# Decoder layer with gated linear attention, cross attention and routed experts

A Trainium2 kernel in raw Bass, and a series of changes to it. Each change is traced through the code, then its result is given.

The kernel is generated by Python: `Lane.do` appends an instruction to one engine's queue and returns a mark, the engine's semaphore with its count, and later work on other queues waits for such marks. Generators for the stages are interleaved by `weave`, and every queue is emitted once at the end. SBUF is reused through `carve`, which hands out words of the areas `early` and `late` by phase; `Ring` keeps the marks that the next user of a buffer must wait for, and four PSUM banks are lent out by `take`. Expert weights are split into bf16 high and low parts inside the area they were loaded into. Routed tokens then pass tile by tile through `tile_x`, `tile_h` and the output stage into `ys`, from which `finish` gathers them for the final normalization.

## The inputs

The reference program's inputs, by name, type and shape:

~~~text
x: float32 [8, 256, 256]
ctx_1024: float32 [8, 77, 256]
mask_1x1xSxS2_if1: int32 [1, 1, 256, 77]
L0_attn_wq: float32 [256, 256]
L0_attn_nq: float32 [256]
L0_attn_wk: float32 [256, 256]
L0_attn_nk: float32 [256]
L0_attn_wv: float32 [512, 256]
L0_attn_nv: float32 [256]
L0_attn_wg: float32 [512, 256]
L0_attn_ng: float32 [256]
L0_attn_wgk1: float32 [16, 256]
L0_attn_ngk1: float32 [256]
L0_attn_wgk2: float32 [256, 16]
L0_attn_bgk2: float32 [256]
L0_attn_ngk2: float32 [16]
L0_attn_wo: float32 [256, 512]
L0_attn_no: float32 [512]
L0_xattn_W_q: float32 [256, 256]
L0_xattn_b_q: float32 [256]
L0_xattn_W_k: float32 [256, 256]
L0_xattn_b_k: float32 [256]
L0_xattn_W_v: float32 [256, 256]
L0_xattn_b_v: float32 [256]
L0_xattn_W_o: float32 [256, 256]
L0_xattn_b_o: float32 [256]
L0_ffn_gate_w: float32 [8, 256]
L0_ffn_gate_bias: float32 [8]
L0_ffn_w1: float32 [8, 512, 256]
L0_ffn_w2: float32 [8, 256, 512]
L0_ffn_w3: float32 [8, 512, 256]
L0_ffn_sw1: float32 [512, 256]
L0_ffn_sw2: float32 [256, 512]
L0_ffn_sw3: float32 [512, 256]
~~~

## The kernel

This version passes the check below. Parts that the changes do not touch are left out, as marked.

~~~python
import itertools
from contextlib import ExitStack
import numpy as np
import concourse.bass as bass
from concourse import mybir
F32 = mybir.dt.float32
BF16 = mybir.dt.bfloat16
I32 = mybir.dt.int32
ALU = mybir.AluOpType
ACT = mybir.ActivationFunctionType
AX = mybir.AxisListType
P = 128
ROUND = 12582912.0
DMA_BYTES_US = 190e3
HOP_US = 0.1
NEXT = "next"
LEVELS = [1, 2, 4, 8, 16, 32, 64]
class Lane:
    ends = {}
    latest = dma_end = 0.0
    def __init__(self, sem, us):
        self.sem, self.count, self.queue, self.met = sem, 0, [], {}
        self.us, self.clock = us, 0.0
    def wait(self, *marks):
        for m in marks:
            if m is None:
                continue
            sem, value = m
            self.clock = max(self.clock, Lane.ends.get((sem.num, value), 0.0))
            if value > self.met.get(sem.num, 0):
                self.met[sem.num] = value
                self.queue.append(lambda e, sem=sem, value=value: e.wait_ge(sem, value))
    def do(self, make, after=(), signal=True, us=None):
        self.wait(*after)
        self.clock += us or self.us
        if not signal:
            self.queue.append(make)
            return None
        self.count += 1
        self.queue.append(lambda e: make(e).then_inc(self.sem, 1))
        Lane.ends[self.sem.num, self.count] = Lane.latest = self.clock + HOP_US
        return (self.sem, self.count)
    def dma(self, make, sem, after=()):
        self.wait(*after)
        self.queue.append(lambda e: make(e).then_inc(sem, 16))
    def last(self):
        return (self.sem, self.count) if self.count else None
class Ring:
    def __init__(self, bufs):
        self.bufs, self.marks, self.released = bufs, [()] * len(bufs), [-1] * len(bufs)
    def buf(self, i):
        return self.bufs[i % len(self.bufs)]
    def free(self, i):
        assert i < len(self.bufs) or self.released[i % len(self.bufs)] == i - len(self.bufs), "taken before its readers are known"
        return self.marks[i % len(self.bufs)]
    def release(self, i, *marks):
        self.marks[i % len(self.bufs)], self.released[i % len(self.bufs)] = marks, i
def decoder_layer(nc, t, out):
    B, L, D = t["x"].shape
    NT = L // P
    TILES = B * NT
    DC = D // P
    DV = t["wvT"].shape[1]
    VC = DV // P
    R = t["wgk1T"].shape[1]
    HEADS = 4
    DK = D // HEADS
    DVH = DV // HEADS
    S2 = t["ctxT"].shape[1] // B
    XH = 16
    XD = D // XH
    HB = XH // 4
    E, F = t["w1T"].shape[0], t["w1T"].shape[2]
    FC = F // P
    NORMS = 5
    JQ, JK, JV, JR, JG = range(NORMS)
    assert DK == 64 and NT == 2 and DC == 2 and HB * S2 <= 512
    with ExitStack() as ctx:
        def sb(name, shape, dt=F32):
            return ctx.enter_context(nc.sbuf_tensor(name, shape, dt))
        EARLY, LATE = 29696, 16256
        early = sb("early", [P, EARLY])
        late = sb("late", [P, LATE])
        place = {"attention": [early, 0], "weights": [early, 0], "prepare": [late, 0], "cross": [late, 0],
                 "experts": [late, 0], "final": [early, 0]}
        place["cross2"] = [late, 10432]
        place["masks"] = [early, EARLY - 8 * P]
        def carve(phase, shape, dt=F32):
            words = int(np.prod(shape[1:])) * {BF16: 2, mybir.dt.int8: 1}.get(dt, 4) // 4
            area, a = place[phase]
            place[phase][1] += words
            assert a + words <= area.shape[1] and phase, (phase, a + words)
            v = area[0:shape[0], a:a + words]
            v = v.bitcast(dt) if dt != F32 else v
            names = "abcd"[:len(shape) - 1]
            if len(shape) > 2:
                v = v.rearrange(f"p ({' '.join(names)}) -> p {' '.join(names)}", **dict(zip(names, shape[1:])))
            return v
        def sem(name):
            return ctx.enter_context(nc.semaphore(name))
        pe, act, dve, pool, sp = (Lane(sem(f"{n}_done"), us) for n, us in (("pe", 0.2), ("act", 0.35), ("dve", 0.28), ("pool", 1.2), ("sp", 0.1)))
        Lane.ends.clear()
        Lane.latest = Lane.dma_end = 0.0
        loads = {}
        def load(dst, src, name, lane=None):
            if name not in loads:
                loads[name] = [sem(f"ld_{name}"), 0]
            loads[name][1] += 16
            lane = lane or sp
            Lane.dma_end = max(Lane.dma_end, lane.clock) + int(np.prod(dst.shape)) * 4 / DMA_BYTES_US
            Lane.ends[loads[name][0].num, loads[name][1]] = Lane.dma_end + 2
            lane.dma(lambda e: e.dma_start(dst, src), loads[name][0])
        def loaded(name):
            return tuple(loads[name])
        def bcast(ap, n):
            a = ap.unsqueeze(1)
            return a.to_broadcast([a.shape[0], n] + list(a.shape[2:]))
        banks = [ctx.enter_context(nc.psum_tensor(f"bank{i}", [P, 512], F32)) for i in range(8)]
        class Work:
            idle = [(n, ()) for n in range(4, 8)]
            def release(self, n, *marks):
                self.idle.append((n, marks))
        work = Work()
        def take():
            n, marks = work.idle.pop(0)
            return n, banks[n], marks
        def spare():
            return len(work.idle) > 1
        x = sb("x", [P, TILES, D])
        ident = sb("ident", [P, P])
        ident_bf = sb("ident_bf", [P, P], BF16)
        ones = sb("ones", [P, P])
        level_mask = carve("attention", [P, 6, P], mybir.dt.int8)
        level_mask_raw = carve("masks", [P, 6, P], I32)
# ... lines 135 to 187 left out
        NTT = (2 * TILES * P + (P - 1) * E) // P
        xs = nc.dram_tensor("x_slots", (NTT * P, D), F32, kind="Internal").ap()
        ys = nc.dram_tensor("y_slots", (NTT * P, D), F32, kind="Internal").ap()
# ... lines 191 to 201 left out
        order = ["wqT", "wkT", "wvT", "wgk1T", "wgT", "woT"]
        def raw(name, buf):
            a, c, w = col[name]
            return buf[:, a:a + c * w]
# ... lines 206 to 218 left out
        for j, n in enumerate(order + ["wgk2"]):
# ... lines 220 to 225 left out
            m1 = dve.do(lambda e, a=tmp: e.tensor_scalar(a, a, -1.0, ROUND, ALU.max, ALU.add), after=[m1])
            w_int_ok = dve.do(lambda e, a=(dst, tmp): e.tensor_scalar(a[0], a[1], ROUND, None, ALU.subtract), after=[m1])
        def w_chunk(name, c, a, b):
            at, _, w = col[name]
            return w_int[:, at + c * w + a:at + c * w + b]
        def rsqrt(v, tmp, out, ready):
            m = act.do(lambda e: e.activation(tmp, v, ACT.Ln), after=[ready])
            m = act.do(lambda e: e.activation(out, tmp, ACT.Exp, scale=-0.5), after=[m])
            yield
            m = dve.do(lambda e: e.tensor_tensor(tmp, out, out, ALU.mult), after=[m])
            m = dve.do(lambda e: e.tensor_tensor(tmp, tmp, v, ALU.mult), after=[m])
            m = dve.do(lambda e: e.tensor_scalar(tmp, tmp, -0.5, 1.5, ALU.mult, ALU.add), after=[m])
            return dve.do(lambda e: e.tensor_tensor(out, out, tmp, ALU.mult), after=[m])
        def ring(name, shape, n=2, dt=F32, phase=None):
            if phase:
                return Ring([carve(phase, shape, dt) for _ in range(n)])
            return Ring([sb(f"{name}{i}", shape, dt) for i in range(n)])
        def abreast(gens):
            gens = list(gens)
            while gens:
                gens = [g for g in gens if next(g, "end") != "end"]
                yield
        xn_r = ring("xn", [P, NORMS, NT * D], 1, phase="attention")
        st_r = ring("st", [P, 64], 3)
        xi_r = ring("xi", [P, NORMS, NT * D], 1, BF16, phase="attention")
        xT_r = ring("xT", [P, NORMS, DC, L], 1, BF16, phase="attention")
        sq_r = ring("sq", [P, D], 2, BF16, phase="attention")
        q_r = ring("q", [P, DC, L], phase="attention")
        k_r = ring("k", [P, DC, L], phase="attention")
        gk_r = ring("gk", [P, DC, L], phase="attention")
        v_r = ring("v", [P, NT, DV], 3, phase="attention")
        sg_r = ring("sg", [P, NT, DV], 3, phase="attention")
        ge_r = ring("ge", [P, DV], 2, phase="attention")
        z_r = ring("z", [P, NT, R], phase="attention")
        zw_r = ring("zw", [P, NT, R], phase="attention")
        zT_r = ring("zT", [R, L], phase="attention")
        S = {}
        def A1(b):
            xb = x[:, b * NT:(b + 1) * NT, :].rearrange("p i d -> p (i d)")
            xn, st, xi, xT = xn_r.buf(b), st_r.buf(b), xi_r.buf(b), xT_r.buf(b)
            m_xn = []
            for j in range(NORMS):
                m_xn.append(pool.do(lambda e, j=j: e.tensor_tensor(xn[:, j].rearrange("p (i d) -> p i d", i=NT), x[:, b * NT:(b + 1) * NT, :], bcast(norm_w[:, j], NT), ALU.mult),
                                    after=[loaded(f"x{b}"), loaded("norm"), *xn_r.free(b)], us=1.1))
                yield
            for i in range(NT):
                n = b * NT + i
                act.wait(*sq_r.free(n), *st_r.free(b))
                m = act.do(lambda e, i=i, n=n: e.activation(sq_r.buf(n)[:], x[:, n, :], ACT.Square, accum_out=st[:, i:i + 1]),
                           after=[loaded(f"x{b}")])
                sq_r.release(n, m)
            yield
# ... lines 278 to 346 left out
            def project(name, j, m_in):
                n, bank, free = take()
                for e_ in range(DC):
                    for c_ in range(DC):
                        m = pe.do(lambda e, e_=e_, c_=c_, bank=bank: e.matmul(bank[:, e_ * L:(e_ + 1) * L], w_chunk(name, c_, e_ * P, (e_ + 1) * P),
                                                                              xT[:, j, c_, :], start=c_ == 0, stop=c_ == DC - 1),
                                  after=[*free, m_in], signal=e_ == DC - 1 and c_ == DC - 1)
                return n, bank[:].rearrange("p (c l) -> p c l", c=DC), m
# ... lines 355 to 385 left out
            for i in range(NT):
                n, bank, free = take()
                for c_ in range(DC):
                    m = pe.do(lambda e, i=i, c_=c_, bank=bank: e.matmul(bank[:], xT[:, JV, c_, i * P:(i + 1) * P], w_chunk("wvT", c_, 0, DV), start=c_ == 0, stop=c_ == DC - 1),
                              after=[*free, copied[1]], signal=c_ == DC - 1)
                if spare():
                    yield
                mv = act.do(lambda e, i=i, bank=bank: e.activation(v[:, i, :], bank[:], ACT.Copy, scale=st[:, 40 + i:41 + i]), after=[m, scales, *v_r.free(b)])
                work.release(n, mv)
                yield
            for i in range(NT):
                n, bank, free = take()
                for c_ in range(DC):
                    m = pe.do(lambda e, i=i, c_=c_, bank=bank: e.matmul(bank[:], xT[:, JG, c_, i * P:(i + 1) * P], w_chunk("wgT", c_, 0, DV), start=c_ == 0, stop=c_ == DC - 1),
                              after=[*free, copied[2]], signal=c_ == DC - 1)
                u_ = b * NT + i
                ge = ge_r.buf(u_)
                if spare():
                    yield
                m1 = act.do(lambda e, i=i, bank=bank, ge=ge: e.activation(ge[:], bank[:], ACT.Exp, scale=st[:, 42 + i:43 + i]), after=[m, scales, *ge_r.free(u_)])
                m1 = act.do(lambda e, ge=ge: e.activation(ge[:], ge[:], ACT.Ln, bias=1.0), after=[m1])
                m1 = act.do(lambda e, ge=ge: e.activation(ge[:], ge[:], ACT.Exp, scale=-1.0), after=[m1])
                if spare():
                    yield
                mg = dve.do(lambda e, i=i, bank=bank, ge=ge: e.scalar_tensor_tensor(sg[:, i, :], bank[:], st[:, 30 + 2 * JG + i:31 + 2 * JG + i], ge[:], ALU.mult, ALU.mult),
                            after=[m1, m, scales, *sg_r.free(b)])
                ge_r.release(u_, mg)
                work.release(n, mg)
                yield
            n, bank, free = take()
            for i in range(NT):
                m = pe.do(lambda e, i=i, bank=bank: e.transpose(bank[0:R, i * P:(i + 1) * P], zw[:, i, :], ident[:]), after=[m_zw, *free], signal=i == NT - 1)
            z_r.release(b, m_zw)
            zw_r.release(b, m)
            if spare():
                yield
            mc = act.do(lambda e, bank=bank: e.activation(zT[:], bank[0:R, 0:L], ACT.Copy), after=[m, *zT_r.free(b)])
            work.release(n, mc)
            yield
            n, bank, free = take()
            for c_ in range(DC):
                m = pe.do(lambda e, c_=c_, bank=bank: e.matmul(bank[:, c_ * L:(c_ + 1) * L], wgk2_int[:, c_ * P:(c_ + 1) * P], zT[:], start=True, stop=True),
                          after=[mc, *free], signal=c_ == DC - 1)
            zT_r.release(b, m)
            xT_r.release(b, m)
            gk = gk_r.buf(b)
            if spare():
                yield
            mgk = act.do(lambda e, bank=bank: e.activation(gk[:], bank[:].rearrange("p (c l) -> p c l", c=DC), ACT.Copy), after=[m, *gk_r.free(b)])
            work.release(n, mgk)
            S[b] = dict(q=mq, k=mk, v=mv, g=mg, gk=mgk, scales=scales)
        gate_r = ring("gate", [P, DC, L], 2, phase="attention")
        Q_r = ring("Q", [P, DC, L], phase="attention")
        tot_r = ring("tot", [P, DC, L], 1, phase="attention")
        A_bufs = [carve("attention", [P, 2, DC, NT, P]) for _ in range(2)]
        A_r = Ring(A_bufs)
        Aoff_r = ring("Aoff", [P, 2, DC, P], 2, phase="attention")
        a_zero = []
        for a in A_bufs:
            a_zero.append(pool.do(lambda e, a=a: e.memset(a[:], 0.0)))
        level_banks = Ring([(banks[0], banks[1]), (banks[2], banks[3])])
        level_n = [0]
        def A2(b):
            q, k, gk, gate, Q, tot = (r.buf(b) for r in (q_r, k_r, gk_r, gate_r, Q_r, tot_r))
            ga = Q
            for c in range(DC):
                m = act.do(lambda e, c=c: e.activation(ga[:, c, :], gk[:, c, :], ACT.Abs, bias=bgk2[:, c:c + 1]), after=[S[b]["gk"], loaded("attn"), *Q_r.free(b)])
                yield
                mm = dve.do(lambda e, c=c: e.tensor_scalar(gk[:, c, :], gk[:, c, :], bgk2[:, c:c + 1], 0.0, ALU.add, ALU.min), after=[m])
            yield
            m = act.do(lambda e: e.activation(ga[:], ga[:], ACT.Exp, scale=-1.0), after=[m])
            m = act.do(lambda e: e.activation(ga[:], ga[:], ACT.Ln, bias=1.0), after=[m])
            yield
            m = dve.do(lambda e: e.tensor_tensor(gk[:], gk[:], ga[:], ALU.subtract), after=[m, mm])
            m_ga = m
            yield
            m_gate = act.do(lambda e: e.activation(gate[:], gk[:], ACT.Exp, scale=1.0 / 16.0), after=[m, *gate_r.free(b)])
            gk_r.release(b, m_gate)
            yield
            mQ = [dve.do(lambda e, c=c: e.tensor_tensor(Q[:, c, :], q[:, c, :], gate[:, c, :], ALU.mult), after=[m_gate, m_ga, S[b]["q"]]) for c in range(DC)]
            mK = [S[b]["k"]] * DC
            mT = [m_gate] * DC
            yield NEXT
            A, Aoff = A_r.buf(b), Aoff_r.buf(b)
            A_free = [*A_r.free(b), a_zero[b % 2]]
            m_A = [[], []]
            for lev, h in enumerate([0] + LEVELS):
                n = level_n[0]
                level_n[0] += 1
                pair = level_banks.buf(n)
                heads = [bank[:].rearrange("p (c i t) -> p c i t", c=DC, i=NT) for bank in pair]
                queries = q if h == 0 else Q
                hs = h if h >= 32 else P
                blocks = [(s0, s0 + h) for s0 in range(0, P, 2 * h)] if h >= 32 else [(0, 0)]
                m_sc = []
                def products(c):
                    pe.wait(*level_banks.free(n), mQ[c], mK[c], S[b]["q"])
                    for i, (s0, t0), hd in itertools.product(range(NT), blocks, range(2)):
                        r0 = hd * DK
                        m = pe.do(lambda e, r0=r0, hd=hd, i=i, s0=s0, t0=t0, hs=hs, heads=heads, queries=queries: e.matmul(
                            heads[hd][s0:s0 + hs, c, i, t0:t0 + hs],
                            k[r0:r0 + DK, c, i * P + s0:i * P + s0 + hs], queries[r0:r0 + DK, c, i * P + t0:i * P + t0 + hs],
                            start=True, stop=True), signal=(i, s0, hd) == (NT - 1, blocks[-1][0], 1), us=0.22 * hs / P)
                    m_sc.append(m)
                def double(c):
                    if not h:
                        return
                    v2 = lambda buf: buf[:, c, :].rearrange("p (n two w) -> p n two w", two=2, w=h)
                    nb = L // (2 * h)
                    at_h = L - 2 * L // h
                    T = gate[:, c, :] if h == 1 else tot[:, c, at_h:at_h + 2 * nb]
                    T = T.rearrange("p (n two) -> p n two", two=2)
                    Qv, Kv = v2(Q), v2(k)
                    mK[c] = pool.do(lambda e, h=h: e.tensor_tensor(Kv[:, :, 0], Kv[:, :, 0], T[:, :, 1:2].to_broadcast([P, nb, h]), ALU.mult), after=[m_sc[c], mT[c]], us=0.38)
                    mQ[c] = dve.do(lambda e, h=h: e.tensor_tensor(Qv[:, :, 1], Qv[:, :, 1], T[:, :, 0:1].to_broadcast([P, nb, h]), ALU.mult), after=[m_sc[c], mT[c]], us=0.2)
                    if h < 64:
                        mT[c] = dve.do(lambda e: e.tensor_tensor(tot[:, c, L - 2 * nb:L - nb], T[:, :, 0], T[:, :, 1], ALU.mult),
                                       after=[mT[c], *tot_r.free(b)], us=0.12)
                products(0)
                yield
                double(0)
                products(1)
                yield
                double(1)
                for hd in range(2):
                    if h < 32:
                        mc = dve.do(lambda e, hd=hd, heads=heads, lev=lev: e.copy_predicated(
                            A[:, hd], bcast(bcast(level_mask[:, lev, :], NT), DC), heads[hd]), after=[*m_sc, mask_ok, *A_free, *m_A[hd]], us=0.6)
                        m_A[hd] = [mc]
                    else:
                        for s0, t0 in blocks:
                            mc = act.do(lambda e, hd=hd, s0=s0, t0=t0, h=h, heads=heads: e.activation(
                                A[s0:s0 + h, hd, :, :, t0:t0 + h], heads[hd][s0:s0 + h, :, :, t0:t0 + h], ACT.Copy), after=[*m_sc, *m_A[hd]], us=0.3)
                level_banks.release(n, mc)
                yield
            n = level_n[0]
            level_n[0] += 1
            pair = level_banks.buf(n)
            pe.wait(*level_banks.free(n), *mQ, *mK)
            for c in range(DC):
                for hd in range(2):
                    r0 = hd * DK
                    m = pe.do(lambda e, hd=hd, r0=r0, c=c, pair=pair: e.matmul(pair[hd][:, c * P:(c + 1) * P], k[r0:r0 + DK, c, 0:P], Q[r0:r0 + DK, c, P:2 * P], start=True, stop=True),
                              signal=hd * c == 1)
            yield
            for hd in range(2):
# ... lines 532 to 543 left out
        st3_r = ring("st3", [P, 32], 2)
        def layer_norm(dst, src, st, ready):
            m = dve.do(lambda e: e.bn_stats(st[:, 0:6], src), after=[ready])
            m = dve.do(lambda e: e.bn_aggr(st[:, 6:8], st[:, 0:6]), after=[m])
            m = dve.do(lambda e: e.tensor_scalar(st[:, 7:8], st[:, 7:8], 1e-5, None, ALU.add), after=[m])
            yield
            m = yield from rsqrt(st[:, 7:8], st[:, 8:9], st[:, 9:10], m)
            yield
            return dve.do(lambda e: e.tensor_scalar(dst, src, st[:, 6:7], st[:, 9:10], ALU.subtract, ALU.mult), after=[m])
        def A3(b):
            readers = [None] * NT
            yield from abreast([A3_tile(b, i, readers) for i in range(NT)])
            for r, k in ((v_r, 0), (A_r, 0), (Aoff_r, 0), (sg_r, 1), (st_r, 2)):
                r.release(b, *[marks[k] for marks in readers])
            S[b]["x1"] = [marks[2] for marks in readers]
# ... lines 559 to 641 left out
        def X(b):
            xkb, xv, x1T, xq = (r.buf(b) for r in (xkb_r, xv_r, x1T_r, xq_r))
            NHC = XH // DC
# ... lines 645 to 724 left out
            def norm(i):
                st = stx_r.buf(b * NT + i)
                out_[i] = yield from layer_norm(x[:, b * NT + i, :], x[:, b * NT + i, :], st[:, 0:12], m)
                stx_r.release(b * NT + i, out_[i])
# ... lines 729 to 766 left out
        def weave(count, stages):
# ... lines 768 to 770 left out
            for stage, parts in stages:
                waiting += [[0.0, stage(b), b, list(parts.items())] for b in range(count)]
            while live or waiting:
                for it in list(waiting):
                    (part, needs), b = it[3][0], it[2]
# ... lines 776 to 825 left out
        CW = DC * F
        WX = 3 * 2 * CW
        w_area = carve("weights", [P, (3 * (E + 1) + 2) * CW])
        w_bf = w_area.bitcast(BF16)
        HI, LO = 0, CW
        def w_part(number, k, part, a, n):
            return w_bf[:, bass.ds(number * WX + k * 2 * CW + part + a, n)]
        split = {}
        def W(b):
            if b:
                return
            early_over = [lane.last() for lane in (pe, act, dve, pool)]
            sp.wait(*early_over)
            sources = [t["sw1T"], t["sw3T"], t["sw2T"]] + [t[w][ex] for ex in range(E) for w in ("w1T", "w3T", "w2T")]
            raw_w = [w_area[:, (q + 2) * CW:(q + 3) * CW] for q in range(len(sources))]
            for q, src in enumerate(sources):
                load(raw_w[q].rearrange("p (c n) -> p c n", c=src.shape[0] // P), src.rearrange("(c p) n -> p c n", p=P), f"weights{q}")
            done = []
            for q in range(len(sources)):
                hi, lo = (w_bf[:, q * 2 * CW + part:q * 2 * CW + part + CW] for part in (HI, LO))
                m = act.do(lambda e, q=q, hi=hi: e.activation(hi, raw_w[q], ACT.Copy), after=[loaded(f"weights{q}"), *early_over, *done[max(0, q - 2):q - 1]])
                m = (pool if q % 3 == 2 else dve).do(lambda e, q=q, hi=hi, lo=lo: e.tensor_tensor(lo, raw_w[q], hi, ALU.subtract), after=[m])
                done.append(m)
                split.setdefault(q // 3, []).append(m)
                yield
        weave(B, [
            (Rt, {"route": lambda b: {"cross out": b + 1}}),
            (X, {"cross in": lambda b: {"gated out": b + 1, "cross scores": b},
                 "cross scores": lambda b: {"cross values": b},
                 "cross values": lambda b: {"cross out": b},
                 "cross out": lambda b: {}}),
# ... lines 857 to 863 left out
        ])
        late_over = [lane.last() for lane in (pe, act, dve, pool)]
        lower = carve("experts", [P, E, E])
        cm = carve("experts", [P, TILES, E, E])
        bi, first, second, sel, incl, incl2, pos = (carve("experts", [P, TILES, E]) for _ in range(7))
        rt = carve("experts", [P, TILES])
# ... lines 870 to 878 left out
        for lane in (act, dve, pool, sp):
            lane.wait(*late_over)
        load(lower, t["lower"].rearrange("a b -> (a b)").partition_broadcast(P).rearrange("p (a b) -> p a b", a=E), "routing")
        load(before, t["before"], "routing")
        load(tile_no, t["tile_no"].partition_broadcast(P), "routing")
        def running_sum(a, b, n, ready):
            m, d = ready, 1
            while d < n:
                dve.do(lambda e, a=a, b=b, d=d: e.tensor_copy(b[:, 0:d], a[:, 0:d]), after=[m])
                m = dve.do(lambda e, a=a, b=b, d=d: e.tensor_tensor(b[:, d:], a[:, d:], a[:, 0:n - d], ALU.add), after=[m])
                a, b, d = b, a, 2 * d
            return a, m
# ... lines 891 to 969 left out
        CH = 256
# ... lines 971 to 979 left out
        act.do(lambda e: e.preload_act_table_set("silu_and_others"), signal=False)
        def two_parts(n, bank, hi, lo, ready, hi_free, lo_free):
            bv = bank[:, 0:DC * hi.shape[2]].rearrange("p (c t) -> p c t", c=DC)
            mh = act.do(lambda e: e.activation(hi, bv, ACT.Copy), after=[ready, *hi_free])
            ml = dve.do(lambda e: e.tensor_tensor(lo, bv, hi, ALU.subtract), after=[mh, *lo_free])
            work.release(n, ml)
            return ml
        x_parts = {}
        def shared_x(job):
            n, bank, free = take()
            for c in range(DC):
                for i in range(CH // P):
                    m = pe.do(lambda e, c=c, i=i: e.transpose(bank[:, c * CH + i * P:c * CH + (i + 1) * P], x[:, job * (CH // P) + i, c * P:(c + 1) * P], ident[:]),
                              after=[*free], signal=c == DC - 1 and i == CH // P - 1)
            x_parts[job] = two_parts(n, bank, xch_r.buf(job), xcl_r.buf(job), m, xch_r.free(job), xcl_r.free(job))
        def shared_h(job, f):
# ... lines 996 to 998 left out
            for k in range(2):
                n = 2 * fj + k
                bank = hb.buf(n)
                pe.wait(*hb.free(n), *hb_before, *split[0], x_parts[job])
                for pi, (part, xx) in enumerate([(HI, xch_r.buf(job)), (HI, xcl_r.buf(job)), (LO, xch_r.buf(job))]):
                    for d in range(DC):
# ... lines 1005 to 1035 left out
        JOBS = TILES * P // CH
        def shared(_):
            ready = None
            shared_x(0)
            for job in range(JOBS):
                if job + 1 < JOBS:
                    shared_x(job + 1)
                for f in range(FC):
                    m = shared_h(job, f)
                    yield
                    if f == 0 and job:
                        shared_y(job - 1, ready)
                        yield
# ... lines 1049 to 1051 left out
        m_ex, m_wgt = S["scattered"]
        m_acc = S["acc"]
        XTN = 4
        xt_r = ring("xt", [P, D], XTN, phase="experts")
        xt_sem = [sem(f"xt{k}") for k in range(XTN)]
        xth_r = ring("xth", [P, DC, P], 2, BF16, phase="experts")
        xtl_r = ring("xtl", [P, DC, P], 2, BF16, phase="experts")
        th_r = ring("th", [P, F], 2, BF16, phase="experts")
        tl_r = ring("tl", [P, F], 2, BF16, phase="experts")
        yt_r = ring("yt", [P, D], 2, phase="experts")
        yt_sem = [sem(f"yt{k}") for k in range(2)]
        marks = {}
        def tile_load(k):
            sp.dma(lambda e: e.dma_start(xt_r.buf(k), xs[k * P:(k + 1) * P, :]), xt_sem[k % XTN], after=[(scattered, 16 * 2 * TILES), *xt_r.free(k)])
        def tile_x(k):
            xt, xh, xl = xt_r.buf(k), xth_r.buf(k), xtl_r.buf(k)
            n, bank, free = take()
            for c in range(DC):
                m = pe.do(lambda e, c=c: e.transpose(bank[:, c * P:(c + 1) * P], xt[:, c * P:(c + 1) * P], ident[:]), after=[(xt_sem[k % XTN], 16 * (k // XTN + 1)), *free], signal=c == DC - 1)
            xt_r.release(k, m)
            ml = two_parts(n, bank, xh, xl, m, xth_r.free(k), xtl_r.free(k))
            marks[k] = {"x": ml}
        def tile_h(k):
            xh, xl, th, tl, sil, h = (*(r.buf(k) for r in (xth_r, xtl_r, th_r, tl_r)), *(r.buf(JOBS * FC + k) for r in (sil_r, h_r)))
            got = []
            pe.wait(m_ex, marks[k]["x"], *[m for p in split.values() for m in p])
            value = {}
            pe.queue.append(lambda e, k=k: value.__setitem__("e", e.value_load(tile_ex[0:1, k:k + 1], min_val=0, max_val=E - 1)))
            marks[k]["e"] = value
            for q in range(2):
                n = 2 * (JOBS * FC + k) + q
                bank = hb.buf(n)
                for f in range(FC):
                    for pi, (w, xx) in enumerate([(HI, xh), (HI, xl), (LO, xh)]):
                        for d in range(DC):
                            m = pe.do(lambda e, bank=bank, w=w, xx=xx, d=d, q=q, f=f, pi=pi: e.matmul(
                                bank[:, f * P:(f + 1) * P], w_part(value["e"] + 1, q, w, d * F + f * P, P), xx[:, d, :], start=pi == 0 and d == 0, stop=pi == 2 and d == DC - 1),
                                after=[*hb.free(n)], signal=f == FC - 1 and pi == 2 and d == DC - 1)
                got.append((n, bank, m))
            xth_r.release(k, m)
            xtl_r.release(k, m)
            m = act.do(lambda e, bank=got[0][1]: e.activation(sil, bank[:], ACT.Silu), after=[got[0][2], *sil_r.free(JOBS * FC + k)])
            hb.release(got[0][0], m)
            m = dve.do(lambda e, bank=got[1][1]: e.tensor_tensor(h, sil, bank[:], ALU.mult), after=[m, got[1][2], *h_r.free(JOBS * FC + k)])
            hb.release(got[1][0], m)
            sil_r.release(JOBS * FC + k, m)
            m_h = act.do(lambda e: e.activation(th, h, ACT.Copy), after=[m, *th_r.free(k)])
            m_l = pool.do(lambda e: e.tensor_tensor(tl, h, th, ALU.subtract), after=[m_h, *tl_r.free(k)])
            h_r.release(JOBS * FC + k, m_l)
            marks[k]["h"] = m_l
        def tile_y(k):
            h_parts, yt, value = (th_r.buf(k), tl_r.buf(k)), yt_r.buf(k), marks[k]["e"]
            n, bank, free = take()
            for pi, (q, w) in enumerate([(0, HI), (0, LO), (1, HI)]):
                for f in range(FC):
                    m = pe.do(lambda e, q=q, w=w, f=f, pi=pi: e.matmul(bank[:, 0:D], h_parts[q][:, f * P:(f + 1) * P], w_part(value["e"] + 1, 2, w, f * D, D),
                              start=pi == 0 and f == 0, stop=pi == 2 and f == FC - 1), after=[marks[k]["h"], *free], signal=pi == 2 and f == FC - 1)
            th_r.release(k, m)
            tl_r.release(k, m)
            m = act.do(lambda e: e.activation(yt, bank[:, 0:D], ACT.Copy), after=[m, *yt_r.free(k)])
            work.release(n, m)
            sp.dma(lambda e: e.dma_start(ys[k * P:(k + 1) * P, :], yt), yt_sem[k % 2], after=[m])
            yt_r.release(k, (yt_sem[k % 2], 16 * (k // 2 + 1)))
        for k in range(XTN - 1):
            tile_load(k)
        for k in range(NTT + 2):
            if k + XTN - 1 < NTT:
                tile_load(k + XTN - 1)
            if k < NTT:
                tile_x(k)
            if 0 <= k - 1 < NTT:
                tile_h(k - 1)
            if 0 <= k - 2 < NTT:
                tile_y(k - 2)
        act.do(lambda e: e.preload_act_table_set("natural_log_exp_and_others"), signal=False)
        YAN = 8
        ya_r = ring("ya", [P, 2, D], YAN, phase="final")
        ya_sem = [sem(f"ya{k}") for k in range(YAN)]
        pool.wait(pe.last())
        y_stored = [(yt_sem[k], 16 * ((NTT - k + 1) // 2)) for k in range(2)]
        stores = sem("stores")
        stf_r = ring("stf", [P, 12], 4)
        def finish(u):
            ya, st = ya_r.buf(u), stf_r.buf(u)
            for k in range(2):
                pool.dma(lambda e, k=k: e.indirect_dma_start(ya[:, k, :], None, ys, bass.IndirectOffsetOnAxis(slot[k][:, u:u + 1], 0)), ya_sem[u % YAN],
                         after=[*y_stored, *ya_r.free(u)])
            yield
# ... lines 1140 to 1143 left out
            m = yield from layer_norm(acc[:, u, :], acc[:, u, :], st[:], m)
            sp.dma(lambda e: e.dma_start(out[u * P:(u + 1) * P, :], acc[:, u, :]), stores, after=[m])
            stf_r.release(u, m)
        for u in range(0, TILES, 4):
            for _ in abreast([finish(u + v) for v in range(4)]):
                pass
        sp.wait((stores, 16 * TILES))
        block = ctx.enter_context(nc.Block())
        for name, lane in (("tensor", pe), ("scalar", act), ("vector", dve), ("gpsimd", pool), ("sync", sp)):
            def emit(e, lane=lane):
                for make in lane.queue:
                    make(e)
            {"tensor": block.tensor, "scalar": block.scalar, "vector": block.vector, "gpsimd": block.gpsimd, "sync": block.sync}[name](emit)
def kernel(**inputs):
# ... lines 1158 to 1161 left out
    B, L, D = a["x"].shape
    DV = a["L0_attn_wv"].shape[0]
    R = a["L0_attn_wgk1"].shape[0]
    HEADS = 4
    f32 = np.float32
    T = lambda w: np.swapaxes(w, -1, -2)
# ... lines 1168 to 1194 left out
    for name, v in laid.items():
        v = np.ascontiguousarray(v)
        arrays[f"in_{name}"] = v
        handles[name] = nc.dram_tensor(f"in_{name}", v.shape, mb.dt.from_np(v.dtype), kind="ExternalInput").ap()
    out = nc.dram_tensor("out", (B * L, D), mb.dt.float32, kind="ExternalOutput").ap()
# ... lines 1200 to 1203 left out
~~~

## The check

Each version is built for the chip and then run in the instruction-level simulator with its race detector on. The run must end, and the outputs must be finite and agree with the reference within bounds. A version can fail by a data race (a PSUM bank conflict among them), a semaphore race, a deadlock, NaN or inf, wrong values, a read of memory that it has not written, or a refusal by the build. The simulator fills memory that was never written with NaN and refuses most reads of bytes that still belong to an earlier tile.

## Change 1, to the kernel above

This one passes the check and is taken as given; some later changes start from it.

~~~diff
--- before.py
+++ after.py
@@ -1058,6 +1058,7 @@
         xtl_r = ring("xtl", [P, DC, P], 2, BF16, phase="experts")
         th_r = ring("th", [P, F], 2, BF16, phase="experts")
         tl_r = ring("tl", [P, F], 2, BF16, phase="experts")
+        hT_r = ring("hT", [P, 2, FC, P], 2, BF16, phase="experts")
         yt_r = ring("yt", [P, D], 2, phase="experts")
         yt_sem = [sem(f"yt{k}") for k in range(2)]
         marks = {}
@@ -1081,12 +1082,11 @@
             for q in range(2):
                 n = 2 * (JOBS * FC + k) + q
                 bank = hb.buf(n)
-                for f in range(FC):
-                    for pi, (w, xx) in enumerate([(HI, xh), (HI, xl), (LO, xh)]):
-                        for d in range(DC):
-                            m = pe.do(lambda e, bank=bank, w=w, xx=xx, d=d, q=q, f=f, pi=pi: e.matmul(
-                                bank[:, f * P:(f + 1) * P], w_part(value["e"] + 1, q, w, d * F + f * P, P), xx[:, d, :], start=pi == 0 and d == 0, stop=pi == 2 and d == DC - 1),
-                                after=[*hb.free(n)], signal=f == FC - 1 and pi == 2 and d == DC - 1)
+                for pi, (xx, w) in enumerate([(xh, HI), (xh, LO), (xl, HI)]):
+                    for d in range(DC):
+                        m = pe.do(lambda e, bank=bank, w=w, xx=xx, d=d, q=q, pi=pi: e.matmul(
+                            bank[:], xx[:, d, :], w_part(value["e"] + 1, q, w, d * F, F), start=pi == 0 and d == 0, stop=pi == 2 and d == DC - 1),
+                            after=[*hb.free(n)], signal=pi == 2 and d == DC - 1)
                 got.append((n, bank, m))
             xth_r.release(k, m)
             xtl_r.release(k, m)
@@ -1099,22 +1099,35 @@
             m_l = pool.do(lambda e: e.tensor_tensor(tl, h, th, ALU.subtract), after=[m_h, *tl_r.free(k)])
             h_r.release(JOBS * FC + k, m_l)
             marks[k]["h"] = m_l
+        def tile_turn(k):
+            th, tl, hT = th_r.buf(k), tl_r.buf(k), hT_r.buf(k)
+            n, bank, free = take()
+            tb = bank[:].bitcast(BF16)
+            for q, part in enumerate((th, tl)):
+                for f in range(FC):
+                    m = pe.do(lambda e, q=q, f=f, part=part: e.transpose(tb[:, (q * FC + f) * P:(q * FC + f + 1) * P], part[:, f * P:(f + 1) * P], ident_bf[:]),
+                              after=[marks[k]["h"], *free], signal=q * FC + f == 2 * FC - 1)
+            th_r.release(k, m)
+            tl_r.release(k, m)
+            tv = tb.rearrange("p (q f t) -> p q f t", q=2, f=FC)
+            m = dve.do(lambda e: e.tensor_copy(hT, tv), after=[m, *hT_r.free(k)])
+            work.release(n, m)
+            marks[k]["hT"] = m
         def tile_y(k):
-            h_parts, yt, value = (th_r.buf(k), tl_r.buf(k)), yt_r.buf(k), marks[k]["e"]
+            hT, yt, value = hT_r.buf(k), yt_r.buf(k), marks[k]["e"]
             n, bank, free = take()
             for pi, (q, w) in enumerate([(0, HI), (0, LO), (1, HI)]):
                 for f in range(FC):
-                    m = pe.do(lambda e, q=q, w=w, f=f, pi=pi: e.matmul(bank[:, 0:D], h_parts[q][:, f * P:(f + 1) * P], w_part(value["e"] + 1, 2, w, f * D, D),
-                              start=pi == 0 and f == 0, stop=pi == 2 and f == FC - 1), after=[marks[k]["h"], *free], signal=pi == 2 and f == FC - 1)
-            th_r.release(k, m)
-            tl_r.release(k, m)
+                    m = pe.do(lambda e, q=q, w=w, f=f, pi=pi: e.matmul(bank[:, 0:D], hT[:, q, f, :], w_part(value["e"] + 1, 2, w, f * D, D),
+                              start=pi == 0 and f == 0, stop=pi == 2 and f == FC - 1), after=[marks[k]["hT"], *free], signal=pi == 2 and f == FC - 1)
+            hT_r.release(k, m)
             m = act.do(lambda e: e.activation(yt, bank[:, 0:D], ACT.Copy), after=[m, *yt_r.free(k)])
             work.release(n, m)
             sp.dma(lambda e: e.dma_start(ys[k * P:(k + 1) * P, :], yt), yt_sem[k % 2], after=[m])
             yt_r.release(k, (yt_sem[k % 2], 16 * (k // 2 + 1)))
         for k in range(XTN - 1):
             tile_load(k)
-        for k in range(NTT + 2):
+        for k in range(NTT + 3):
             if k + XTN - 1 < NTT:
                 tile_load(k + XTN - 1)
             if k < NTT:
@@ -1122,7 +1135,9 @@
             if 0 <= k - 1 < NTT:
                 tile_h(k - 1)
             if 0 <= k - 2 < NTT:
-                tile_y(k - 2)
+                tile_turn(k - 2)
+            if 0 <= k - 3 < NTT:
+                tile_y(k - 3)
         act.do(lambda e: e.preload_act_table_set("natural_log_exp_and_others"), signal=False)
         YAN = 8
         ya_r = ring("ya", [P, 2, D], YAN, phase="final")
~~~

## Change 2, on top of change 1

~~~diff
--- before.py
+++ after.py
@@ -1127,7 +1127,7 @@
             yt_r.release(k, (yt_sem[k % 2], 16 * (k // 2 + 1)))
         for k in range(XTN - 1):
             tile_load(k)
-        for k in range(NTT + 3):
+        for k in range(NTT + 2):
             if k + XTN - 1 < NTT:
                 tile_load(k + XTN - 1)
             if k < NTT:
~~~

The change shortens the expert tile loop from NTT + 3 to NTT + 2 iterations and leaves the offsets of its stages as they are. Two things are to be checked: whether tile_turn and tile_y still run for every tile below NTT, and whether the yt_sem counts that y_stored makes finish wait for are all reached.

`for k in range(NTT + 2):` gives k the values 0 to NTT + 1. `tile_turn(k - 2)` therefore reaches tile NTT - 1, and all NTT tiles are transposed. `tile_y(k - 3)` ends at NTT + 1 - 3 = NTT - 2, so tile NTT - 1 never gets its last matmuls and its `sp.dma` into `ys` is never queued.

That `sp.dma` is what raises `yt_sem[k % 2]`, by 16 a tile. Let s be (NTT - 1) % 2. `y_stored` asks `yt_sem[s]` for 16 * ((NTT - s + 1) // 2), which counts tiles s, s + 2 and so on up to NTT - 1. One of those stores is missing, so the semaphore ends 16 short. The other semaphore counts up to tile NTT - 2 and is met.

In `finish`, `pool.dma` places `*y_stored` ahead of the gathers. Pool stops there, and `ya_sem[0]` never receives the 2 * 16 counts of u = 0. The last rows of `ys` also stay unwritten, but every gather that could read them stands behind this wait, so the run hangs first.

Verdict: it deadlocks.

Result: the version deadlocked.

~~~text
DeadlockException: Deadlock detected!
simulate(): machine quiescent with 17 timeline(s) still parked — deadlock:
  core 0 I-10366: parked on SemWait { wait: SyncWait { sync_type: semaphore, id: 102, ant_name: Some("dve_done"), wait_mode: sem_ge_imm, wait_value: Some(1680), wait_reg: None }, receive_overhead_ns: 8 }
  core 0 I-10368: parked on DeviceAcquire { device: Engine { engine: Activation, component: WAIT_STAGE }, role: OTHER, parts: DeviceParts { mask: 65535, mode: 0 } }
  core 0 I-10370: parked on DeviceAcquire { device: Engine { engine: Activation, component: WAIT_STAGE }, role: OTHER, parts: DeviceParts { mask: 65535, mode: 0 } }
  core 0 I-10372: parked on DeviceAcquire { device: Engine { engine: Activation, component: WAIT_STAGE }, role: OTHER, parts: DeviceParts { mask: 65535, mode: 0 } }
[cut]
~~~

## Change 3, on top of change 1

~~~diff
--- before.py
+++ after.py
@@ -17,7 +17,7 @@
 LEVELS = [1, 2, 4, 8, 16, 32, 64]
 class Lane:
     ends = {}
-    latest = dma_end = 0.0
+    latest = 0.0
     def __init__(self, sem, us):
         self.sem, self.count, self.queue, self.met = sem, 0, [], {}
         self.us, self.clock = us, 0.0
@@ -100,16 +100,12 @@
             return ctx.enter_context(nc.semaphore(name))
         pe, act, dve, pool, sp = (Lane(sem(f"{n}_done"), us) for n, us in (("pe", 0.2), ("act", 0.35), ("dve", 0.28), ("pool", 1.2), ("sp", 0.1)))
         Lane.ends.clear()
-        Lane.latest = Lane.dma_end = 0.0
         loads = {}
         def load(dst, src, name, lane=None):
             if name not in loads:
                 loads[name] = [sem(f"ld_{name}"), 0]
             loads[name][1] += 16
-            lane = lane or sp
-            Lane.dma_end = max(Lane.dma_end, lane.clock) + int(np.prod(dst.shape)) * 4 / DMA_BYTES_US
-            Lane.ends[loads[name][0].num, loads[name][1]] = Lane.dma_end + 2
-            lane.dma(lambda e: e.dma_start(dst, src), loads[name][0])
+            (lane or sp).dma(lambda e: e.dma_start(dst, src), loads[name][0])
         def loaded(name):
             return tuple(loads[name])
         def bcast(ap, n):
@@ -844,7 +840,7 @@
             for q in range(len(sources)):
                 hi, lo = (w_bf[:, q * 2 * CW + part:q * 2 * CW + part + CW] for part in (HI, LO))
                 m = act.do(lambda e, q=q, hi=hi: e.activation(hi, raw_w[q], ACT.Copy), after=[loaded(f"weights{q}"), *early_over, *done[max(0, q - 2):q - 1]])
-                m = (pool if q % 3 == 2 else dve).do(lambda e, q=q, hi=hi, lo=lo: e.tensor_tensor(lo, raw_w[q], hi, ALU.subtract), after=[m])
+                m = (dve if q % 2 else pool).do(lambda e, q=q, hi=hi, lo=lo: e.tensor_tensor(lo, raw_w[q], hi, ALU.subtract), after=[m])
                 done.append(m)
                 split.setdefault(q // 3, []).append(m)
                 yield
~~~

The change drops the estimate of load completion times from Lane and load, and alternates the subtractions in W between pool and dve by the parity of q. Two things are to be checked: whether writing hi and lo of q waits for the subtraction that reads raw_w[q - 2], and whether the order weave picks without load times leaves every wait satisfiable.

In words of `w_area`, `raw_w[q]` covers (q + 2) * CW to (q + 3) * CW. `hi` and `lo` of q are 2 * CW bf16 elements from q * 2 * CW, that is words q * CW to (q + 1) * CW: exactly `raw_w[q - 2]`. The last reader of those words is the subtraction of q - 2, which itself waits for the act copy of them. The copy into `hi` waits for `done[max(0, q - 2):q - 1]`, which is the one mark `done[q - 2]` from q = 2 on, and `lo` follows that copy. A mark carries its own lane's semaphore, so the order holds for pool and dve alike. All operands are SBUF, which pool can reach.

`Lane.wait` queues `e.wait_ge(sem, value)` from the mark and `met` alone; `Lane.ends.get(..., 0.0)` feeds only `clock`. `do` appends the increment before it returns a mark, and `load` appends its transfer before `loaded` can report the count. Each entry thus waits only for entries appended earlier. Whatever order `weave` picks, the earliest unfinished entry can proceed, and no circle forms.

Verdict: it passes the check.

Result: the version passed the check.

## Change 4, on top of change 3

~~~diff
--- before.py
+++ after.py
@@ -11,7 +11,6 @@
 AX = mybir.AxisListType
 P = 128
 ROUND = 12582912.0
-DMA_BYTES_US = 190e3
 HOP_US = 0.1
 NEXT = "next"
 LEVELS = [1, 2, 4, 8, 16, 32, 64]
@@ -401,8 +400,6 @@
                 m1 = act.do(lambda e, i=i, bank=bank, ge=ge: e.activation(ge[:], bank[:], ACT.Exp, scale=st[:, 42 + i:43 + i]), after=[m, scales, *ge_r.free(u_)])
                 m1 = act.do(lambda e, ge=ge: e.activation(ge[:], ge[:], ACT.Ln, bias=1.0), after=[m1])
                 m1 = act.do(lambda e, ge=ge: e.activation(ge[:], ge[:], ACT.Exp, scale=-1.0), after=[m1])
-                if spare():
-                    yield
                 mg = dve.do(lambda e, i=i, bank=bank, ge=ge: e.scalar_tensor_tensor(sg[:, i, :], bank[:], st[:, 30 + 2 * JG + i:31 + 2 * JG + i], ge[:], ALU.mult, ALU.mult),
                             after=[m1, m, scales, *sg_r.free(b)])
                 ge_r.release(u_, mg)
@@ -446,7 +443,6 @@
             ga = Q
             for c in range(DC):
                 m = act.do(lambda e, c=c: e.activation(ga[:, c, :], gk[:, c, :], ACT.Abs, bias=bgk2[:, c:c + 1]), after=[S[b]["gk"], loaded("attn"), *Q_r.free(b)])
-                yield
                 mm = dve.do(lambda e, c=c: e.tensor_scalar(gk[:, c, :], gk[:, c, :], bgk2[:, c:c + 1], 0.0, ALU.add, ALU.min), after=[m])
             yield
             m = act.do(lambda e: e.activation(ga[:], ga[:], ACT.Exp, scale=-1.0), after=[m])
@@ -454,7 +450,6 @@
             yield
             m = dve.do(lambda e: e.tensor_tensor(gk[:], gk[:], ga[:], ALU.subtract), after=[m, mm])
             m_ga = m
-            yield
             m_gate = act.do(lambda e: e.activation(gate[:], gk[:], ACT.Exp, scale=1.0 / 16.0), after=[m, *gate_r.free(b)])
             gk_r.release(b, m_gate)
             yield
@@ -483,26 +478,21 @@
                             k[r0:r0 + DK, c, i * P + s0:i * P + s0 + hs], queries[r0:r0 + DK, c, i * P + t0:i * P + t0 + hs],
                             start=True, stop=True), signal=(i, s0, hd) == (NT - 1, blocks[-1][0], 1), us=0.22 * hs / P)
                     m_sc.append(m)
-                def double(c):
-                    if not h:
-                        return
-                    v2 = lambda buf: buf[:, c, :].rearrange("p (n two w) -> p n two w", two=2, w=h)
-                    nb = L // (2 * h)
-                    at_h = L - 2 * L // h
-                    T = gate[:, c, :] if h == 1 else tot[:, c, at_h:at_h + 2 * nb]
-                    T = T.rearrange("p (n two) -> p n two", two=2)
-                    Qv, Kv = v2(Q), v2(k)
-                    mK[c] = pool.do(lambda e, h=h: e.tensor_tensor(Kv[:, :, 0], Kv[:, :, 0], T[:, :, 1:2].to_broadcast([P, nb, h]), ALU.mult), after=[m_sc[c], mT[c]], us=0.38)
-                    mQ[c] = dve.do(lambda e, h=h: e.tensor_tensor(Qv[:, :, 1], Qv[:, :, 1], T[:, :, 0:1].to_broadcast([P, nb, h]), ALU.mult), after=[m_sc[c], mT[c]], us=0.2)
-                    if h < 64:
-                        mT[c] = dve.do(lambda e: e.tensor_tensor(tot[:, c, L - 2 * nb:L - nb], T[:, :, 0], T[:, :, 1], ALU.mult),
-                                       after=[mT[c], *tot_r.free(b)], us=0.12)
-                products(0)
-                yield
-                double(0)
-                products(1)
-                yield
-                double(1)
+                    if h:
+                        v2 = lambda buf, w: buf[:, c, 0:2 * w * (L // (2 * w))].rearrange("p (n two w) -> p n two w", two=2, w=w)
+                        nb = L // (2 * h)
+                        at_h = L - 2 * L // h
+                        T = gate[:, c, :] if h == 1 else tot[:, c, at_h:at_h + 2 * nb]
+                        T = T.rearrange("p (n two) -> p n two", two=2)
+                        Qv, Kv = v2(Q, h), v2(k, h)
+                        mQ[c] = dve.do(lambda e, Qv=Qv, T=T, h=h, nb=nb: e.tensor_tensor(
+                            Qv[:, :, 1], Qv[:, :, 1], T[:, :, 0:1].to_broadcast([P, nb, h]), ALU.mult), after=[m, mT[c]], us=0.2)
+                        mK[c] = pool.do(lambda e, Kv=Kv, T=T, h=h, nb=nb: e.tensor_tensor(
+                            Kv[:, :, 0], Kv[:, :, 0], T[:, :, 1:2].to_broadcast([P, nb, h]), ALU.mult), after=[m, mT[c]], us=0.38)
+                        if h < 64:
+                            mT[c] = dve.do(lambda e, T=T, c=c, nb=nb: e.tensor_tensor(tot[:, c, L - 2 * nb:L - nb], T[:, :, 0], T[:, :, 1], ALU.mult),
+                                           after=[mT[c], *tot_r.free(b)], us=0.12)
+                    yield
                 for hd in range(2):
                     if h < 32:
                         mc = dve.do(lambda e, hd=hd, heads=heads, lev=lev: e.copy_predicated(
~~~

The change deletes DMA_BYTES_US, drops yields in A1 and A2, and puts the doubling step and a yield into the body of products, in place of double and the calls after it. Two things are to be checked: whether the scaling of Q and k follows the matmuls that read them, and whether each level's matmuls write heads before A is filled from it.

The diff keeps the line `def products(c):` and moves the scaling of `Q` and `k`, with a `yield`, into its body. It deletes `products(0)` and `products(1)` along with the calls of `double`. A function with a `yield` runs only when its result is iterated, and here it is not even called. Its `pe.wait`, its matmuls and its scaling are never queued, so scaling has no matmul to follow, and `m_sc` stays empty.

At lev 0 of b = 0, n is 0 and the pair is `(banks[0], banks[1])`. Control passes from the `def` to `for hd in range(2):`. Since h is 0, dve gets a `copy_predicated` from `heads[0]`, all 512 columns of bank 0, after `mask_ok` and `A_free` only. The first matmul that A2 queues into a level pair comes after the eight levels.

The read therefore meets unwritten PSUM. A chip would be harmed too: the Trainium skill's PSUM page says a kernel starts with what the previous one left, and that would enter `A`. The unscaled `Q` and `k` are a second fault, used only later.

Verdict: it reads memory that it has not written, or goes out of bounds.

Result: the version read memory that it had not written, or went out of bounds.

~~~text
RuntimeError: Attempt to read data for psum tensor bank0 (id: 1) accessed memory that's uninitialized
~~~
